# A change to a kernel

A Trainium2 kernel in raw Bass. Each change is traced through the code before it is run; then its result is given, and at the end why.

## The inputs

The reference program's inputs, by name, type and shape:

~~~text
x: float32 [4, 256, 128]
ctx_768: float32 [4, 512, 96]
g_xattn: float32 [1]
g_ffn: float32 [1]
L0_xattn_Wq: float32 [128, 128]
L0_xattn_bq: float32 [128]
L0_xattn_Wk: float32 [96, 128]
L0_xattn_bk: float32 [128]
L0_xattn_Wv: float32 [96, 128]
L0_xattn_bv: float32 [128]
L0_ffn_norm1_w: float32 [128]
L0_ffn_norm2_w: float32 [128]
L0_ffn_wq: float32 [128, 128]
L0_ffn_wk: float32 [128, 128]
L0_ffn_wv: float32 [128, 128]
L0_ffn_wo: float32 [128, 128]
L0_ffn_router_w: float32 [128, 8]
L0_ffn_sh_gate: float32 [128, 256]
L0_ffn_sh_up: float32 [128, 256]
L0_ffn_sh_down: float32 [256, 128]
L0_ffn_e_gate: float32 [8, 128, 256]
L0_ffn_e_up: float32 [8, 128, 256]
L0_ffn_e_down: float32 [8, 256, 128]
~~~

## The kernel

This version passes the check below. Parts that the changes do not touch are left out, as marked.

~~~python
from contextlib import ExitStack
import concourse.bass as bass
from concourse import mybir
ALU = mybir.AluOpType
ACT = mybir.ActivationFunctionType
AX_X = mybir.AxisListType.X
F32 = mybir.dt.float32
F32R = mybir.dt.float32r
I32 = mybir.dt.int32
P = 128
LN_EPS = 1e-5
RMS_EPS = 1e-6
LAG = 12
PV_LAG = LAG + 2
NSTACK = 3
M_STEPS = [("mT0", 8, 8), ("mT1", 16, 16)]
C_STEPS = [("uT0", 30, 30), ("uT1", 31, 31), ("cT", 33, 33), ("wo", 35, 35), ("square", 36, 36), ("h2", 37, 37),
           ("h2T", 40, 40), ("router", 42, 42)]
ROUTE_STEPS = [("route_exp1", 42, 42), ("route_top", 44, 44), ("route_exp2", 44, 44), ("route_weights", 45, 45)]
FIRST_STEPS = """f0 g0 xn0 f1 z0 q0 g1 s0 xn1 s1 p0 f2 q1 o0 p1 s2 g2 o1 s3 n0 p2 xn2 h0 o2 k0 p3 t0
                 q2 o3 s4 n1 w0 f3 s5 h1""".split()
MIXED_STEPS = {0: "p4", 1: "k1 g3", 2: "z1 o4", 3: "p5 xn3", 4: "o5", 5: "q3 n2", 6: "s6", 7: "h2 s7", 8: "p6 w1", 9: "k2 o6 z2 m0", 10: "p7",
               11: "o7", 12: "n3 m1", 14: "h3", 15: "m2 m3", 17: "k3", 18: "m4", 27: "c3", 31: "w2", 42: "m5 m6 m7 m8", 47: "w3"}
BANKS = {"turn": (0, 1, 6), "proj": (2, 3, 7), "sum": (4, 5), "misc": (4, 5)}
EARLY_AT = {47: 1, 62: 1}
EARLY_FROM, EARLY_EVERY = 64, 2
WARM = 11
NEP = 6
NRAW = 2
def bank_uses(kinds, uses):
    place, taken, count = {}, {}, {}
    for n, (kind, use) in enumerate(uses):
        bank = min(kinds[kind], key=lambda i: taken.get(i, i - 8))
        place[use] = (bank, count.get(bank, 0))
        taken[bank], count[bank] = n, count.get(bank, 0) + 1
    return place
def flamingo_block(nc, x_tiles, ctx_T, attn_w, ffn_w, expert_w, out, NB, L):
    D = x_tiles.shape[2]
    KROWS, _, LK = ctx_T.shape
    KD = attn_w.shape[1] - 3 * D - 3
    DC = KD - 1
    NEXP, _, EW = expert_w.shape
    NE = NEXP - 1
    FF = EW // 3
    NT = NB * L // P
    TB = L // P
    KC = LK // P
    DH = 8
    NH = D // DH
    NQ = NH // 4
    SCALE_X = float(D) ** -0.5
    SCALE_H = float(DH) ** -0.5
    NHEADS = NB * NH
    NG = NH // 2
    NSEL = 96
    groups = [range(0, 2), range(2, NB)]
    def step_of(text):
        return text.rstrip("0123456789"), int(text.lstrip("abcdefghijklmnopqrstuvwxyz"))
    fill_at, read_at = {}, {}
    for b in range(NB):
        steps = M_STEPS + C_STEPS + (ROUTE_STEPS if b % 2 else [])
        for step, fill, read in steps:
            fill_at.setdefault(16 * b + fill, []).append((step, b))
            read_at.setdefault(16 * b + read, []).append((step, b))
    SLOTS_A = max(read_at) + 1
    dense = [(0, 0), (0, 1)] + [(e, b) for b in range(2) for e in range(1, NEXP)]
    dense += [(e, b) for b in range(2, NB) for e in range(NEXP)]
    ND = len(dense)
    last_exp = NHEADS - 1 + LAG
    order = [step_of(text) for text in FIRST_STEPS]
    begun = 0
    tanh_items = []
    def item(n):
        return [("up", n)] + ([("down", n - 1)] if n else [])
    for i in range(SLOTS_A):
        order.append(("a", i))
        order += [step_of(text) for text in MIXED_STEPS.get(i, "").split()]
        if i in EARLY_AT or i >= EARLY_FROM and (i - EARLY_FROM) % EARLY_EVERY == 0:
            order += item(begun)
            if i <= last_exp:
# ... lines 81 to 86 left out
    for stage, i in order:
# ... lines 88 to 103 left out
        if stage == "a":
            if i < NHEADS:
                uses.append(("turn", ("max", i)))
            if 0 <= i - LAG < NHEADS:
                uses.append(("proj", ("exp", i - LAG)))
            if 0 <= i - PV_LAG < NHEADS and (i - PV_LAG) % 4 == 3:
                uses.append(("sum", ("pv", (i - PV_LAG) // 4)))
            for step, b in fill_at.get(i, []):
# ... lines 112 to 121 left out
    with ExitStack() as ctx:
        def sb(name, shape, dt=F32):
            return ctx.enter_context(nc.sbuf_tensor(name, shape, dt))
        def sem(name):
            return ctx.enter_context(nc.semaphore(name))
        banks = [ctx.enter_context(nc.psum_tensor(f"bank{i}", [P, 512], F32)) for i in range(8)]
        filled = [sem(f"filled{i}") for i in range(8)]
        emptied = [sem(f"emptied{i}") for i in range(8)]
        ident = sb("ident", [P, P])
        tg = sb("tg", [P, 2])
        attn_s = sb("attn_s", [P, 3 * D + KD + 3])
# ... lines 133 to 137 left out
        ffn_s = sb("ffn_s", [P, 4 * D + NE + 2])
        wqk = ffn_s[:, 0:2 * D].rearrange("k (i m) -> k i m", i=2)
        wv_s, wo_s = ffn_s[:, 2 * D:3 * D], ffn_s[:, 3 * D:4 * D]
        router_s = ffn_s[:, 4 * D:4 * D + NE]
        n1_s, n2_s = ffn_s[:, 4 * D + NE:4 * D + NE + 1], ffn_s[:, 4 * D + NE + 1:4 * D + NE + 2]
        router_pad = sb("router_pad", [D, P])
        xs = sb("xs", [P, NT, D])
        x1 = sb("x1", [P, NT, D])
        y = sb("y", [P, NT, D])
        early = sb("early", [P, 2 * NB * LK + 2 * LK + 2 * KC * P])
        ctxT = early[0:KROWS, 0:NB * LK].rearrange("p (b k) -> p b k", b=NB)
        vx = early[:, NB * LK:2 * NB * LK].rearrange("p (a d) -> p a d", d=D)
        probs = early[:, 2 * NB * LK:2 * NB * LK + 2 * LK].rearrange("p (n k) -> p n k", n=2)
        probsT = early[:, 2 * NB * LK + 2 * LK:].rearrange("p (n c t) -> p n c t", n=2, c=KC)
        silu = early[:, 0:2 * 2 * L].rearrange("p (n f) -> p n f", n=2)
        act_t = early[:, 4 * L:8 * L].rearrange("p (n f) -> p n f", n=2)
        qT = sb("qT", [P, NB, L])
        xnT = sb("xnT", [D, NB, L])
        bn6 = sb("bn6", [P, 2, NT, 6])
        mv = sb("mv", [P, 2, NT, 2])
        small = sb("small", [P, 12, NT])
        neg_half = sb("neg_half", [P, 2, TB])
        ms2 = sb("ms2", [P, NT])
        split = sb("split", [P, 2, 2, 2, L], F32R)
        vh = sb("vh", [P, 2 * TB, NH, 32])
        q_st = sb("q_st", [P, NSTACK, NG, L], F32R)
        k_st = sb("k_st", [P, NSTACK, NH, L], F32R)
        h2hl = split[:].rearrange("p n h q s -> p (n h q s)").rearrange("p (h s) -> p h s", h=2)
        h2hi, h2lo = h2hl[:, 0], h2hl[:, 1]
        mxs = sb("mxs", [P, 2, TB, NSEL])
        ep = sb("ep", [P, NEP, TB, L])
        u = early[:, 2 * NB * LK:2 * NB * LK + NQ * L].rearrange("p (g s) -> p g s", g=NQ)
        rden = sb("rden", [P, TB, NH])
        cn = sb("cn", [P, TB, NH, DH])
        cT = sb("cT", [D, L])
        h2 = sb("h2", [P, TB, D])
        h2T = early[:, 2 * NB * LK + NQ * L:2 * NB * LK + NQ * L + 2 * L].rearrange("p (n s) -> p n s", n=2)
        rt = sb("rt", [P, 12, NT, NE])
        rs = sb("rs", [P, 12, NT])
        widx = sb("widx", [P, NE])
        cw = sb("cw", [P, NT, NE])
        raw = sb("raw", [P, NRAW, 2, FF])
        down_s = sb("down_s", [P, 2, NEXP * D])
        whi, wlo = sb("whi", [D, NEXP * 2 * FF], F32R), sb("wlo", [D, NEXP * 2 * FF], F32R)
        warm = whi[:, (NEXP - 1) * 2 * FF:]
        ld_x = [sem(f"ld_x{i}") for i in range(2)]
        ld_ctx = [sem(f"ld_ctx{i}") for i in range(2)]
        ld_attn, ld_ffn = sem("ld_attn"), sem("ld_ffn")
        ld_raw, ld_down = [sem(f"ld_raw{e}") for e in range(NRAW)], [sem(f"ld_down{e}") for e in range(NEXP)]
        out_stored = sem("out_stored")
        pool_step, dve_step = sem("pool_step"), sem("dve_step")
        ident_ready, tg_ready, xb_ready = sem("ident_ready"), sem("tg_ready"), sem("xb_ready")
        router_ready, vh_ready, mxs_ready = sem("router_ready"), sem("vh_ready"), sem("mxs_ready")
        pads_ready, picks_ready = sem("pads_ready"), sem("picks_ready")
        stacked = [sem(f"stacked{b}") for b in range(NB)]
        xn_ready, hs_ready, hi_ready = sem("xn_ready"), sem("hs_ready"), sem("hi_ready")
        nb_ready = sem("nb_ready")
        norm1_in, norm1_out, norm2_in, norm2_out, norm3_out = (
            sem("norm1_in"), sem("norm1_out"), sem("norm2_in"), sem("norm2_out"), sem("norm3_out"))
        ms2_ready, h2_ready, h2s_ready, w_split = sem("ms2_ready"), sem("h2_ready"), sem("h2s_ready"), sem("w_split")
        tanh_ready, warm_ready, bqk_ready = sem("tanh_ready"), sem("warm_ready"), sem("bqk_ready")
        route_in, route_exp = sem("route_in"), sem("route_exp")
        def b_of(use):
            return banks[place[use][0]]
        def may_fill(eng, use):
            bank, before = place[use]
            if before:
                eng.wait_ge(emptied[bank], before)
        def full(use):
            return filled[place[use][0]]
        def is_full(eng, use):
            bank, before = place[use]
            eng.wait_ge(filled[bank], before + 1)
        def free(use):
            return emptied[place[use][0]]
        def is_read(eng, use):
            bank, before = place[use]
            eng.wait_ge(emptied[bank], before + 1)
        def k_slot(h):
            return (h % 2) * NG + h // 2
        block = ctx.enter_context(nc.Block())
        def load_expert(sp, e):
            if e >= NRAW:
                sp.wait_ge(w_split, e - NRAW + 1)
            sp.dma_start(raw[:, e % NRAW].rearrange("p k f -> p (k f)"),
                         expert_w[e, :, 0:2 * FF]).then_inc(ld_raw[e % NRAW], 16)
            sp.dma_start(down_s[:, :, e * D:(e + 1) * D],
                         expert_w[e, :, 2 * FF:3 * FF].rearrange("p (f d) -> p f d", f=2)).then_inc(ld_down[e], 16)
        def stack(eng, b, heads):
            s = b % NSTACK
            eng.wait_ge(hi_ready, b + 1)
            is_read(eng, ("qk2", b))
            if b >= NSTACK:
                is_full(eng, ("exp", NH * (b - NSTACK + 1) - 1))
            for p in heads:
                for a in range(2):
                    for c in range(2):
                        r = 32 * p + 16 * a + 8 * c
                        for qk, part, stack in ((0, a, q_st[r:r + 8, s]), (1, c, k_st[r:r + 8, s, p * NG:(p + 1) * NG])):
                            rows = split[64 * p:64 * p + 64, b % 2, part, qk, :].bitcast(F32)
                            eng.dma_start(stack.bitcast(F32), rows).then_inc(stacked[b], 16)
        @block.sync
        def _(sp):
            sp.dma_start(attn_s[:], attn_w).then_inc(ld_attn, 16)
            sp.dma_start(xs[:, 0:4], x_tiles[:, 0:4]).then_inc(ld_x[0], 16)
            sp.dma_start(ctxT[:, 0:1], ctx_T[:, 0:1]).then_inc(ld_ctx[0], 16)
            sp.dma_start(xs[:, 4:8], x_tiles[:, 4:8]).then_inc(ld_x[1], 16)
            sp.dma_start(ctxT[:, 1:4], ctx_T[:, 1:4]).then_inc(ld_ctx[1], 16)
            sp.dma_start(ffn_s[:], ffn_w).then_inc(ld_ffn, 16)
            for e in range(NRAW):
                load_expert(sp, e)
            stack(sp, 0, (0,))
            for b in range(1, NSTACK):
                stack(sp, b, (0, 1))
            for e in range(NRAW, 5):
                load_expert(sp, e)
            stack(sp, NSTACK, (0, 1))
            for e in range(5, NEXP):
                load_expert(sp, e)
            for b in range(NB):
                is_read(sp, ("down", max(n for n, it in enumerate(dense) if it[1] == b)))
                sp.dma_start(out[:, TB * b:TB * (b + 1)], x1[:, TB * b:TB * (b + 1)]).then_inc(out_stored, 16)
            sp.wait_ge(out_stored, 16 * NB)
        @block.gpsimd
        def _(pool):
            done = [0]
            def step(ins):
                done[0] += 1
                ins.then_inc(pool_step, 1)
                pool.wait_ge(pool_step, done[0])
            step(nc.gpsimd.memset(ident[:], 0.0))
            nc.gpsimd.affine_select(out=ident[:], in_=ident[:], compare_op=ALU.not_equal, fill=1.0, base=0,
                                    pattern=[[-1, P]], channel_multiplier=1).then_inc(ident_ready, 1)
            step(nc.gpsimd.memset(neg_half[:], -0.5))
            nc.gpsimd.memset(router_pad[:], 0.0).then_inc(pool_step, 1)
            for i in range(NE):
                last = nc.gpsimd.memset(widx[:, i:i + 1], float(NE - i))
            last.then_inc(pool_step, 1)
            done[0] += 2
            pool.wait_ge(ident_ready, 1)
            pool.wait_ge(pool_step, done[0])
            def norm1(b):
                ts = slice(b * TB, (b + 1) * TB)
                pool.wait_ge(norm1_in, b + 1)
                nc.gpsimd.tensor_tensor(small[:, 8, ts], small[:, 0, ts], neg_half[:, 0], ALU.pow).then_inc(norm1_out, 1)
            def norm2(b):
                ts = slice(b * TB, (b + 1) * TB)
                pool.wait_ge(norm2_in, b + 1)
                nc.gpsimd.tensor_tensor(small[:, 5:7, ts], small[:, 3:5, ts], neg_half[:], ALU.pow).then_inc(norm2_out, 1)
            def norm3(b):
                ts = slice(b * TB, (b + 1) * TB)
                pool.wait_ge(ms2_ready, TB * (b + 1))
                step(nc.gpsimd.tensor_scalar(small[:, 7, ts], ms2[:, ts], RMS_EPS, None, ALU.add))
                nc.gpsimd.tensor_tensor(small[:, 11, ts], small[:, 7, ts], neg_half[:, 0], ALU.pow).then_inc(norm3_out, 1)
            def clear_pads(s):
                words = k_st[:, s].bitcast(F32)
                step(nc.gpsimd.memset(words[0:32, NG:], 0.0))
                step(nc.gpsimd.memset(words[32:64, :NG], 0.0))
                picks = ident[64:NSEL, 64:64 + NH].rearrange("r (g p) -> r p g", p=2)
                for p in range(2):
                    if s > 0:
                        step(nc.gpsimd.tensor_copy(k_st[64:NSEL, s, p * NG:(p + 1) * NG, :],
                                                   picks[:, p].unsqueeze(2).broadcast_to([32, NG, L])))
                nc.gpsimd.memset(q_st[64:NSEL, s].bitcast(F32), 0.0).then_inc(pads_ready, 1)
                pool.wait_ge(pads_ready, s + 1)
            def clear_maxima(b):
                is_full(pool, ("exp", NH * (b - NSTACK + 1) - 1))
                pool.wait_ge(w_split, 5)
                nc.gpsimd.memset(q_st[64:NSEL, b % NSTACK].bitcast(F32), 0.0).then_inc(pads_ready, 1)
                pool.wait_ge(pads_ready, b + 1)
            def add_bias(b):
                pool.wait_ge(ld_x[b // 2], 16)
                pool.wait_ge(xn_ready, b + 1)
                xb = xs[:, b * TB:(b + 1) * TB, :]
                nc.gpsimd.tensor_tensor(xb, xb, bv_row.unsqueeze(1).broadcast_to([P, TB, D]),
                                        ALU.add).then_inc(xb_ready, 1)
            def split_weights(e):
                pool.wait_ge(ld_raw[e % NRAW], 16 * (e // NRAW + 1))
                if e == NEXP - 1:
                    is_full(pool, ("fold", 0))
                ws = slice(e * 2 * FF, (e + 1) * 2 * FF)
                words = raw[:, e % NRAW].rearrange("p k f -> p (k f)")
                step(nc.gpsimd.tensor_copy(whi[:, ws], words))
                nc.gpsimd.tensor_tensor(wlo[:, ws], words, whi[:, ws].bitcast(F32), ALU.subtract).then_inc(w_split, 1)
            def split_h2(b):
                is_read(pool, ("h2T", b))
                if b == 0:
                    pool.wait_ge(stacked[2], 256)
                    pool.wait_ge(stacked[3], 256)
                hs = slice(b * L, (b + 1) * L)
                step(nc.gpsimd.tensor_copy(h2hi[:, hs], h2T[:, b % 2, :]))
                nc.gpsimd.tensor_tensor(h2lo[:, hs], h2T[:, b % 2, :], h2hi[:, hs].bitcast(F32),
                                        ALU.subtract).then_inc(h2s_ready, 1)
            def tables():
                nc.gpsimd.memset(mxs[:], 0.0).then_inc(mxs_ready, 1)
                step(nc.gpsimd.memset(vh[:], 0.0))
                nc.gpsimd.memset(vh[:, :, :, DH:DH + 1], 1.0).then_inc(vh_ready, 1)
                pool.wait_ge(ld_ffn, 16)
                nc.gpsimd.tensor_copy(router_pad[:, 0:NE], router_s).then_inc(router_ready, 1)
            for stage, i in order:
                if stage == "f":
                    norm1(i)
                elif stage == "g":
                    if i == 0:
                        pool.wait_ge(ld_attn, 16)
                        pool.wait_ge(tg_ready, 1)
                        step(nc.gpsimd.tensor_scalar(bv_row, bv_row, tg[:, 0:1], None, ALU.mult))
                    add_bias(i)
                elif stage == "o" and i % TB == TB - 1:
                    norm2(i // TB)
                elif stage == "z":
                    if i > 0:
                        pool.wait_ge(norm1_out, 3)
                        pool.wait_ge(xb_ready, 3)
                        pool.wait_ge(norm2_out, 1)
                        pool.wait_ge(router_ready, 1)
                    clear_pads(i)
                elif stage == "t":
                    tables()
                elif stage == "m":
                    split_weights(i)
                elif stage == "c":
                    clear_maxima(i)
                elif stage == "a":
                    for kind, b in read_at.get(i, []):
                        if kind == "square":
                            norm3(b)
                        if kind == "h2T":
                            split_h2(b)
        @block.scalar
        def _(act):
            act.wait_ge(ld_attn, 16)
            nc.scalar.activation(tg[:], gates, ACT.Tanh).then_inc(tg_ready, 1)
            is_full(act, ("fold", 0))
            nc.scalar.copy(bqk_s[:], b_of(("fold", 0))[0:KD, P:P + 1]).then_inc(bqk_ready, 1)
            nc.scalar.copy(Wqk_s[:], b_of(("fold", 0))[:, 0:KD]).then_inc(free(("fold", 0)), 1)
            def copy_picks(s):
                picks = ident[64:NSEL, 64:64 + NH].rearrange("r (g p) -> r p g", p=2)
                for p in range(2):
                    nc.scalar.copy(k_st[64:NSEL, s, p * NG:(p + 1) * NG, :],
                                   picks[:, p].unsqueeze(2).broadcast_to([32, NG, L])).then_inc(picks_ready, 1)
            act.wait_ge(ident_ready, 1)
            copy_picks(0)
            def v_out(b):
                is_full(act, ("v", b))
                nc.scalar.copy(vx[:, b * KC:(b + 1) * KC, :].rearrange("p c d -> p (c d)"),
                               b_of(("v", b))[:]).then_inc(free(("v", b)), 1)
            def x_exp(i):
                act.wait_ge(nb_ready, i + 1)
                if i >= 2:
                    is_full(act, ("pT", i - 2))
                nc.scalar.activation(probs[:, i % 2, :], b_of(("s", i))[:], ACT.Exp, bias=small[:, 1, i:i + 1],
                                     scale=SCALE_X, accum_out=small[:, 2, i:i + 1]).then_inc(free(("s", i)), 1)
            def x_turned(i):
                is_full(act, ("pT", i))
                if i >= 2:
                    is_full(act, ("o", i - 2))
                nc.scalar.copy(probsT[:, i % 2].rearrange("p c t -> p (c t)"),
                               b_of(("pT", i))[:]).then_inc(free(("pT", i)), 1)
            def h_turned(b):
                is_full(act, ("hT", b))
                if b == 0:
                    act.wait_ge(ld_ffn, 16)
                nc.scalar.activation(xnT[:, b, :], b_of(("hT", b))[:, 0:L], ACT.Copy, scale=n1_s).then_inc(free(("hT", b)), 1)
            def qk_split(b):
                is_full(act, ("qk2", b))
                if b >= 2:
                    act.wait_ge(stacked[b - 2], 256)
                nc.scalar.copy(split[:, b % 2, 0].rearrange("p q s -> p (q s)"),
                               b_of(("qk2", b))[:]).then_inc(hi_ready, 1)
            def v_split(b):
                is_full(act, ("v2", b))
                if b == 0:
                    act.wait_ge(vh_ready, 1)
                if b >= 2:
                    is_full(act, ("pv", NQ * (b - 1) - 1))
                nc.scalar.copy(vh[:, b % 2 * TB:(b % 2 + 1) * TB, :, 0:DH],
                               b_of(("v2", b))[:, 0:TB * D].rearrange("p (t h d) -> p t h d", t=TB, h=NH)
                               ).then_inc(free(("v2", b)), 1)
            def misc(step, b):
                if step in ("mT0", "mT1"):
                    half = int(step[2])
                    use = ("mT", b, half)
                    is_full(act, use)
                    rows = b_of(use)[64:NSEL, 0:L].unsqueeze(1).broadcast_to([32, NG // 2, L])
                    nc.scalar.mul(q_st[64:NSEL, b % NSTACK, 4 * half:4 * half + 4, :], rows, -1.0).then_inc(free(use), 1)
                if step == "cT":
                    is_full(act, ("cT", b))
                    nc.scalar.copy(cT[:], b_of(("cT", b))[:, 0:L]).then_inc(free(("cT", b)), 1)
                if step == "square":
                    is_read(act, ("wo", b))
                    if b >= 1:
                        is_full(act, ("h2T", b - 1))
                    for j in range(TB):
                        i = b * TB + j
                        last = nc.scalar.activation(h2[:, j, :], y[:, i, :], ACT.Square, scale=float(D) ** -0.5,
                                                    accum_out=ms2[:, i:i + 1])
                        last.then_inc(ms2_ready, 1)
                if step == "h2T":
                    is_full(act, ("h2T", b))
                    if b >= 2:
                        act.wait_ge(h2s_ready, b - 1)
                    nc.scalar.activation(h2T[:, b % 2, :], b_of(("h2T", b))[:, 0:L], ACT.Copy,
                                         scale=n2_s).then_inc(free(("h2T", b)), 1)
                g = b // 2
                ts = slice(4 * g, 4 * g + 4)
                if step == "route_exp1":
                    act.wait_ge(route_in, 2 * g + 1)
                    nc.scalar.activation(rt[:, 3, ts, :], rt[:, 2, ts, :], ACT.Exp).then_inc(route_exp, 1)
                if step == "route_exp2":
                    act.wait_ge(route_in, 2 * g + 2)
                    nc.scalar.activation(rs[:, 7, ts], rs[:, 6, ts], ACT.Exp).then_inc(route_exp, 1)
            def a_slot(slot):
                n = slot - LAG
                if 0 <= n < NHEADS:
                    is_full(act, ("exp", n))
                    if n >= NEP:
                        is_full(act, ("pv", (n - NEP) // 4))
                    nc.scalar.activation(ep[:, n % NEP].rearrange("p t s -> p (t s)"), b_of(("exp", n))[:],
                                         ACT.Exp, scale=SCALE_H).then_inc(free(("exp", n)), 1)
                n = slot - PV_LAG - 1
                if 0 <= n < NHEADS and n % 4 == 3:
                    g = n // 4
                    is_full(act, ("pv", g))
                    if g >= NQ:
                        for j in range(TB):
                            is_full(act, ("uT", g // NQ - 1, j))
                    nc.scalar.copy(u[:, g % NQ, :], b_of(("pv", g))[:, 0:L]).then_inc(free(("pv", g)), 1)
                for step, b in read_at.get(slot, []):
                    misc(step, b)
            def dense_up(n):
                is_full(act, ("gate", n))
                if n >= 2:
                    is_read(act, ("up", n - 2))
                if n in tanh_items:
                    nc.scalar.activation(silu[:, n % 2], b_of(("gate", n))[:], ACT.Tanh, scale=0.5).then_inc(tanh_ready, 1)
                else:
                    nc.scalar.activation(silu[:, n % 2], b_of(("gate", n))[:],
                                         ACT.Silu).then_inc(free(("gate", n)), 1)
# ... lines 477 to 496 left out
        def _(dve):
            done = [0]
            def step(ins):
                done[0] += 1
                ins.then_inc(dve_step, 1)
                dve.wait_ge(dve_step, done[0])
            def norm_stats(k, b, src):
                for i in range(b * TB, (b + 1) * TB):
                    last = nc.vector.bn_stats(bn6[:, k, i, :], src[:, i, :])
                    last.then_inc(dve_step, 1)
                done[0] += TB
                dve.wait_ge(dve_step, done[0])
                for i in range(b * TB, (b + 1) * TB):
                    last = nc.vector.bn_aggr(mv[:, k, i, :], bn6[:, k, i, :])
                    last.then_inc(dve_step, 1)
                done[0] += TB
                dve.wait_ge(dve_step, done[0])
            def first_stats(b):
                dve.wait_ge(ld_x[b // 2], 16)
                norm_stats(0, b, xs)
                ts = slice(b * TB, (b + 1) * TB)
                nc.vector.tensor_scalar(small[:, 0, ts], mv[:, 0, ts, 1], LN_EPS, None, ALU.add).then_inc(norm1_in, 1)
            def first_norm(b):
                dve.wait_ge(norm1_out, b + 1)
                for i in range(b * TB, (b + 1) * TB):
                    last = nc.vector.tensor_scalar(y[:, i, :], xs[:, i, :], mv[:, 0, i, 0:1], small[:, 8, i:i + 1],
                                                   ALU.subtract, ALU.mult)
                last.then_inc(xn_ready, 1)
            def xn_turn(b):
                is_full(dve, ("xnT", b))
                nc.vector.tensor_copy(xnT[:, b, :], b_of(("xnT", b))[:, 0:L]).then_inc(free(("xnT", b)), 1)
            def q_bias(b):
                if b == 0:
                    dve.wait_ge(bqk_ready, 1)
                is_full(dve, ("q", b))
                nc.vector.tensor_scalar(qT[0:KD, b, :], b_of(("q", b))[0:KD, 0:L], bqk_s[:], None,
                                        ALU.add).then_inc(free(("q", b)), 1)
            def second_stats(b):
                ts = slice(b * TB, (b + 1) * TB)
                norm_stats(1, b, x1)
                step(nc.vector.tensor_scalar(small[:, 3, ts], mv[:, 1, ts, 1], LN_EPS, None, ALU.add))
                step(nc.vector.reciprocal(small[:, 0, ts], small[:, 3, ts]))
                step(nc.vector.tensor_tensor(small[:, 4, ts], mv[:, 1, ts, 1], small[:, 0, ts], ALU.mult))
                nc.vector.tensor_scalar(small[:, 4, ts], small[:, 4, ts], RMS_EPS, None, ALU.add).then_inc(norm2_in, 1)
            def second_norm(b):
                dve.wait_ge(norm2_out, b + 1)
                for i in range(b * TB, (b + 1) * TB):
                    last = nc.vector.tensor_scalar(y[:, i, :], x1[:, i, :], mv[:, 1, i, 0:1], small[:, 5, i:i + 1],
                                                   ALU.subtract, ALU.mult)
                    last.then_inc(dve_step, 1)
                done[0] += TB
                dve.wait_ge(dve_step, done[0])
                for i in range(b * TB, (b + 1) * TB):
                    last = nc.vector.tensor_scalar(xs[:, i, :], y[:, i, :], small[:, 6, i:i + 1], None, ALU.mult)
                last.then_inc(hs_ready, 1)
            def x_max(i):
                is_full(dve, ("s", i))
                step(nc.vector.reduce_max(small[:, 7, i:i + 1], b_of(("s", i))[:], AX_X))
                nc.vector.tensor_scalar(small[:, 1, i:i + 1], small[:, 7, i:i + 1], -SCALE_X, None,
                                        ALU.mult).then_inc(nb_ready, 1)
            def x_out(i):
# ... lines 558 to 561 left out
                step(nc.vector.tensor_scalar(small[:, 10, i:i + 1], small[:, 9, i:i + 1], tg[:, 0:1], None, ALU.mult))
                dve.wait_ge(xb_ready, i // TB + 1)
                is_full(dve, ("o", i))
                nc.vector.scalar_tensor_tensor(out=x1[:, i, :], in0=b_of(("o", i))[:, 0:D],
# ... lines 566 to 571 left out
            def qk_rest(b):
                dve.wait_ge(hi_ready, b + 1)
                is_full(dve, ("qk2", b))
                nc.vector.tensor_tensor(split[:, b % 2, 1].rearrange("p q s -> p (q s)"), b_of(("qk2", b))[:],
                                        split[:, b % 2, 0].rearrange("p q s -> p (q s)").bitcast(F32),
                                        ALU.subtract).then_inc(free(("qk2", b)), 1)
            def routing(kind, g):
# ... lines 579 to 581 left out
                def spread(col):
                    return rs[:, col, ts].unsqueeze(2).broadcast_to(wide)
                lg, d1, ex, pr, eq, key, oh1, p2, oh2 = (rt[:, c, ts, :] for c in (1, 2, 3, 4, 5, 6, 7, 8, 9))
                order = widx[:].unsqueeze(1).broadcast_to(wide)
                if kind == "router":
                    is_read(dve, ("router", groups[g][-1]))
# ... lines 588 to 615 left out
            def misc(kind, b):
                ts = slice(b * TB, (b + 1) * TB)
                if kind in ("uT0", "uT1"):
# ... lines 619 to 621 left out
                    step(nc.vector.reciprocal(rden[:, j, :], heads[:, :, DH]))
                    if b >= 1 and j == 0:
                        is_full(dve, ("cT", b - 1))
                    nc.vector.tensor_tensor(cn[:, j], heads[:, :, 0:DH],
                                            rden[:, j, :].unsqueeze(2).broadcast_to([P, NH, DH]),
                                            ALU.mult).then_inc(free(("uT", b, j)), 1)
                if kind == "wo":
# ... lines 629 to 633 left out
                    step(nc.vector.scalar_tensor_tensor(out=xb, in0=yb, scalar=tg[:, 1:2], in1=xb,
                                                        op0=ALU.mult, op1=ALU.add))
                if kind == "h2":
                    dve.wait_ge(norm3_out, b + 1)
                    for j in range(TB):
                        i = b * TB + j
                        last = nc.vector.tensor_scalar(h2[:, j, :], y[:, i, :], small[:, 11, i:i + 1], None, ALU.mult)
                    last.then_inc(h2_ready, 1)
                if kind == "router":
# ... lines 643 to 649 left out
            def a_slot(slot):
                n = slot
                if n < NHEADS:
                    half, h = n // 8, n % NH
                    if n == 0:
                        dve.wait_ge(mxs_ready, 1)
                    if n % 8 == 0 and half >= 2:
                        is_full(dve, ("mT", (half - 2) // 2, half % 2))
                    is_full(dve, ("max", n))
                    nc.vector.tensor_reduce(mxs[:, half % 2, :, 64 + h:65 + h],
                                            b_of(("max", n))[:].rearrange("p (t s) -> p t s", t=TB),
                                            AX_X, ALU.max).then_inc(free(("max", n)), 1)
                for kind, b in read_at.get(slot, []):
                    misc(kind, b)
            def dense_up(n):
# ... lines 665 to 673 left out
                if n in tanh_items:
                    nc.vector.scalar_tensor_tensor(out=out_t, in0=gated, scalar=0.5, in1=b_of(up)[:],
                                                   op0=ALU.mult, op1=ALU.mult).then_inc(free(up), 1)
                else:
                    nc.vector.tensor_tensor(out_t, gated, b_of(up)[:], ALU.mult).then_inc(free(up), 1)
            def dense_down(n):
                e, b = dense[n]
                is_full(dve, ("down", n))
                for j in range(TB):
                    i = TB * b + j
                    c = tg[:, 1:2] if e == 0 else cw[:, i, e - 1:e]
                    last = nc.vector.scalar_tensor_tensor(out=x1[:, i, :], in0=b_of(("down", n))[:, j * D:(j + 1) * D],
                                                          scalar=c, in1=x1[:, i, :], op0=ALU.mult, op1=ALU.add)
                last.then_inc(free(("down", n)), 1)
                is_read(dve, ("down", n))
# ... lines 689 to 713 left out
        def _(pe):
            def written(use):
                is_read(pe, use)
            def xn_turn(b):
                pe.wait_ge(xn_ready, b + 1)
                may_fill(pe, ("xnT", b))
                for j in range(TB):
                    last = pe.transpose(b_of(("xnT", b))[:, j * P:(j + 1) * P], y[:, b * TB + j, :], ident[:])
                last.then_inc(full(("xnT", b)), 1)
            def q_proj(b):
# ... lines 724 to 735 left out
            def x_scores(i):
                b = i // TB
                if i % TB == 0:
                    written(("q", b))
                may_fill(pe, ("s", i))
                pe.matmul(b_of(("s", i))[:], qT[0:KD, b, (i % TB) * P:(i % TB + 1) * P], ctxT[0:KD, b, :],
                          start=True, stop=True).then_inc(full(("s", i)), 1)
            def x_turn(i):
                written(("s", i))
                may_fill(pe, ("pT", i))
                for c in range(KC):
                    last = pe.transpose(b_of(("pT", i))[:, c * P:(c + 1) * P], probs[:, i % 2, c * P:(c + 1) * P], ident[:])
                last.then_inc(full(("pT", i)), 1)
            def x_out(i):
                written(("pT", i))
                written(("v", i // TB))
                may_fill(pe, ("o", i))
                for c in range(KC):
                    last = pe.matmul(b_of(("o", i))[:, 0:D], probsT[:, i % 2, c, :], vx[:, (i // TB) * KC + c, :],
                                     start=(c == 0), stop=(c == KC - 1))
                last.then_inc(full(("o", i)), 1)
            def h_turn(b):
                pe.wait_ge(hs_ready, b + 1)
                may_fill(pe, ("hT", b))
                for j in range(TB):
                    last = pe.transpose(b_of(("hT", b))[:, j * P:(j + 1) * P], xs[:, b * TB + j, :], ident[:])
                last.then_inc(full(("hT", b)), 1)
            def qk_proj(b):
                written(("hT", b))
                if b == 0:
                    pe.wait_ge(ld_ffn, 16)
                may_fill(pe, ("qk2", b))
                for i in range(2):
                    last = pe.matmul(b_of(("qk2", b))[:, i * L:(i + 1) * L], wqk[:, i, :], xnT[:, b, :],
                                     start=True, stop=True)
                last.then_inc(full(("qk2", b)), 1)
            def v2_proj(b):
                written(("hT", b))
                may_fill(pe, ("v2", b))
                for j in range(TB):
                    last = pe.matmul(b_of(("v2", b))[:, j * D:(j + 1) * D], xnT[:, b, j * P:(j + 1) * P], wv_s,
                                     start=True, stop=True)
                last.then_inc(full(("v2", b)), 1)
            def misc(step, b):
                if step in ("mT0", "mT1"):
                    half = int(step[2])
                    use = ("mT", b, half)
                    is_read(pe, ("max", NH * b + 8 * half + 7))
                    may_fill(pe, use)
                    for j in range(TB):
                        last = pe.transpose(b_of(use)[0:NSEL, j * P:(j + 1) * P], mxs[:, half, j, :], ident[:])
                    last.then_inc(full(use), 1)
                if step in ("uT0", "uT1"):
                    j = int(step[2])
                    is_read(pe, ("pv", NQ * (b + 1) - 1))
                    may_fill(pe, ("uT", b, j))
                    for g in range(NQ):
                        last = pe.transpose(b_of(("uT", b, j))[:, g * P:(g + 1) * P], u[:, g, j * P:(j + 1) * P],
                                            ident[:])
                    last.then_inc(full(("uT", b, j)), 1)
                if step == "cT":
                    for j in range(TB):
                        written(("uT", b, j))
                    may_fill(pe, ("cT", b))
                    for j in range(TB):
                        last = pe.transpose(b_of(("cT", b))[:, j * P:(j + 1) * P], cn[:, j].rearrange("p h d -> p (h d)"),
                                            ident[:])
                    last.then_inc(full(("cT", b)), 1)
                if step == "wo":
                    written(("cT", b))
                    may_fill(pe, ("wo", b))
                    for j in range(TB):
                        last = pe.matmul(b_of(("wo", b))[:, j * D:(j + 1) * D], cT[:, j * P:(j + 1) * P], wo_s,
                                         start=True, stop=True)
                    last.then_inc(full(("wo", b)), 1)
                if step == "h2T":
                    pe.wait_ge(h2_ready, b + 1)
                    may_fill(pe, ("h2T", b))
                    for j in range(TB):
                        last = pe.transpose(b_of(("h2T", b))[:, j * P:(j + 1) * P], h2[:, j, :], ident[:])
                    last.then_inc(full(("h2T", b)), 1)
                if step == "router":
                    is_read(pe, ("h2T", b))
                    if b == 0:
                        pe.wait_ge(router_ready, 1)
                    may_fill(pe, ("router", b))
                    for j in range(TB):
                        last = pe.matmul(b_of(("router", b))[:, j * P:(j + 1) * P], h2T[:, b % 2, j * P:(j + 1) * P],
                                         router_pad[:], start=True, stop=True)
                    last.then_inc(full(("router", b)), 1)
            def a_slot(slot):
                n = slot
                if n < NHEADS:
                    b, h = n // NH, n % NH
                    if n == 0:
                        pe.wait_ge(picks_ready, 2)
                    if h == 0:
                        pe.wait_ge(pads_ready, b + 1)
                        pe.wait_ge(stacked[b], 256)
                    may_fill(pe, ("max", n))
                    for j in range(TB):
                        last = pe.matmul(b_of(("max", n))[:, j * L:(j + 1) * L],
                                         q_st[0:NSEL, b % NSTACK, h // 2, j * P:(j + 1) * P],
                                         k_st[0:NSEL, b % NSTACK, k_slot(h), :], start=True, stop=True)
                    last.then_inc(full(("max", n)), 1)
                n = slot - LAG
                if 0 <= n < NHEADS:
                    b, h = n // NH, n % NH
                    if h % 8 == 0:
                        written(("mT", b, h // 8))
                    may_fill(pe, ("exp", n))
                    for j in range(TB):
                        last = pe.matmul(b_of(("exp", n))[:, j * L:(j + 1) * L],
                                         k_st[0:NSEL, b % NSTACK, k_slot(h), j * P:(j + 1) * P],
                                         q_st[0:NSEL, b % NSTACK, h // 2, :], start=True, stop=True)
                    last.then_inc(full(("exp", n)), 1)
                n = slot - PV_LAG
                if 0 <= n < NHEADS and n % 4 == 3:
                    b, g = n // NH, n // 4
                    is_read(pe, ("exp", n - 1))
                    is_read(pe, ("exp", n))
                    written(("v2", b))
                    may_fill(pe, ("pv", g))
                    for j in range(TB):
                        for m in range(4 * g, 4 * g + 4):
                            r = 32 * (m % 4)
                            last = pe.matmul(b_of(("pv", g))[r:r + 32, 0:L], vh[:, b % 2 * TB + j, m % NH, :],
                                             ep[:, m % NEP, j, :], start=(j == 0), stop=(j == TB - 1),
                                             tile_position=(0, r))
                    last.then_inc(full(("pv", g)), 1)
                for step, b in fill_at.get(slot, []):
                    misc(step, b)
            def dense_up(n):
                e, b = dense[n]
                pe.wait_ge(w_split, e + 1)
                pe.wait_ge(h2s_ready, b + 1)
                hs = slice(b * L, (b + 1) * L)
                for i, use in ((0, ("gate", n)), (1, ("up", n))):
                    may_fill(pe, use)
                    for k in range(2):
                        bank = b_of(use)[:, k * L:(k + 1) * L]
                        fs = slice(((2 * e + i) * 2 + k) * P, ((2 * e + i) * 2 + k + 1) * P)
                        pe.matmul(bank, whi[:, fs], h2hi[:, hs], start=True, stop=False)
                        pe.matmul(bank, whi[:, fs], h2lo[:, hs], start=False, stop=False)
                        last = pe.matmul(bank, wlo[:, fs], h2hi[:, hs], start=False, stop=True)
                    last.then_inc(full(use), 1)
            def dense_down(n):
                e, b = dense[n]
                is_read(pe, ("up", n))
                pe.wait_ge(ld_down[e], 16)
                may_fill(pe, ("down", n))
                for j in range(TB):
                    for f in range(2):
                        last = pe.matmul(b_of(("down", n))[:, j * D:(j + 1) * D],
                                         act_t[:, n % 2, f * L + j * P:f * L + (j + 1) * P],
                                         down_s[:, f, e * D:(e + 1) * D], start=(f == 0), stop=(f == 1))
                last.then_inc(full(("down", n)), 1)
# ... lines 893 to 923 left out
def kernel(**inputs):
# ... lines 925 to 930 left out
    NB, L, D = x.shape
    NE = get["ffn_router_w"].shape[1]
    f32 = x.dtype
    def rows(a):
        return np.broadcast_to(a.reshape(1, -1), (D, a.size))
    def whole(a):
        return np.concatenate([a, np.zeros((D - a.shape[0], a.shape[1]), f32)])
    def by_parity(w):
        return w.reshape(D, 8, 2, 8).transpose(0, 2, 3, 1).reshape(D, D)
# ... lines 940 to 944 left out
    def expert(gate, up, down):
        return np.concatenate([gate, up, down.reshape(2, D, D).transpose(1, 0, 2).reshape(D, 2 * D)], 1)
# ... lines 947 to 958 left out
    args = [nc.dram_tensor(k, a.shape, _mybir.dt.from_np(a.dtype), kind="ExternalInput").ap() for k, a in arrays.items()]
    out = nc.dram_tensor("out_0_dram", arrays["x_tiles"].shape, _mybir.dt.from_np(f32), kind="ExternalOutput").ap()
# ... lines 961 to 964 left out
~~~

## The check

Each version is built for the chip and then run in the instruction-level simulator with its race detector on. The run must end, and the outputs must be finite and agree with the reference within bounds. A version can fail by a data race, a semaphore race, a deadlock, NaN or inf, wrong values, a read of memory that it has not written, or a refusal by the build. The simulator fills memory that was never written with NaN and refuses most reads of bytes that still belong to an earlier tile. The race detector takes semaphore waits and drains, with what follows from them, as order. Queue order serves between TensorE's matmuls and transposes, except in the row-tile case below; on another engine it does not order a compute instruction's write after an earlier compute instruction's read, whatever the distance. It also counts as data races, when nothing orders them, two engines on one PSUM bank and 32-partition quadrant, reads included; two matmuls from different row tiles of one tiling mode into one bank and quadrant; and two Pool instructions in which different Q7 cores both read or both write the same 16 partitions, the cores being counted from each operand's start partition. A wait on an engine's compute instruction covers its earlier compute instructions. Most reads of SBUF or PSUM bytes last written under another tensor's name are refused, padding included.

## Change 1, to the kernel above

~~~diff
--- before.py
+++ after.py
@@ -19,7 +19,7 @@
 ROUTE_STEPS = [("route_exp1", 42, 42), ("route_top", 44, 44), ("route_exp2", 44, 44), ("route_weights", 45, 45)]
 FIRST_STEPS = """f0 g0 xn0 f1 z0 q0 g1 s0 xn1 s1 p0 f2 q1 o0 p1 s2 g2 o1 s3 n0 p2 xn2 h0 o2 k0 p3 t0
                  q2 o3 s4 n1 w0 f3 s5 h1""".split()
-MIXED_STEPS = {0: "p4", 1: "k1 g3", 2: "z1 o4", 3: "p5 xn3", 4: "o5", 5: "q3 n2", 6: "s6", 7: "h2 s7", 8: "p6 w1", 9: "k2 o6 z2 m0", 10: "p7",
+MIXED_STEPS = {0: "p4", 1: "k1 g3", 2: "o4", 3: "p5 xn3", 4: "o5", 5: "q3 n2", 6: "s6", 7: "h2 s7", 8: "p6 w1", 9: "k2 o6 m0", 10: "p7",
                11: "o7", 12: "n3 m1", 14: "h3", 15: "m2 m3", 17: "k3", 18: "m4", 27: "c3", 31: "w2", 42: "m5 m6 m7 m8", 47: "w3"}
 BANKS = {"turn": (0, 1, 6), "proj": (2, 3, 7), "sum": (4, 5), "misc": (4, 5)}
 EARLY_AT = {47: 1, 62: 1}
@@ -189,6 +189,7 @@
         ident_ready, tg_ready, xb_ready = sem("ident_ready"), sem("tg_ready"), sem("xb_ready")
         router_ready, vh_ready, mxs_ready = sem("router_ready"), sem("vh_ready"), sem("mxs_ready")
         pads_ready, picks_ready = sem("pads_ready"), sem("picks_ready")
+        padded = [sem(f"padded{s}") for s in range(NSTACK)]
         stacked = [sem(f"stacked{b}") for b in range(NB)]
         xn_ready, hs_ready, hi_ready = sem("xn_ready"), sem("hs_ready"), sem("hi_ready")
         nb_ready = sem("nb_ready")
@@ -236,6 +237,12 @@
                         for qk, part, stack in ((0, a, q_st[r:r + 8, s]), (1, c, k_st[r:r + 8, s, p * NG:(p + 1) * NG])):
                             rows = split[64 * p:64 * p + 64, b % 2, part, qk, :].bitcast(F32)
                             eng.dma_start(stack.bitcast(F32), rows).then_inc(stacked[b], 16)
+        def copy_pads(sp, s):
+            words, maxima = k_st[:].bitcast(F32), q_st[:].bitcast(F32)
+            sp.dma_start(words[0:32, s, NG:], words[0:32, 0, NG:]).then_inc(padded[s], 16)
+            sp.dma_start(words[32:64, s, :NG], words[32:64, 0, :NG]).then_inc(padded[s], 16)
+            sp.dma_start(words[64:NSEL, s], words[64:NSEL, 0]).then_inc(padded[s], 16)
+            sp.dma_start(maxima[64:NSEL, s], maxima[64:NSEL, 0]).then_inc(padded[s], 16)
         @block.sync
         def _(sp):
             sp.dma_start(attn_s[:], attn_w).then_inc(ld_attn, 16)
@@ -247,7 +254,10 @@
             for e in range(NRAW):
                 load_expert(sp, e)
             stack(sp, 0, (0,))
+            sp.wait_ge(picks_ready, 2)
+            sp.wait_ge(pads_ready, 1)
             for b in range(1, NSTACK):
+                copy_pads(sp, b)
                 stack(sp, b, (0, 1))
             for e in range(NRAW, 5):
                 load_expert(sp, e)
@@ -293,18 +303,13 @@
                 words = k_st[:, s].bitcast(F32)
                 step(nc.gpsimd.memset(words[0:32, NG:], 0.0))
                 step(nc.gpsimd.memset(words[32:64, :NG], 0.0))
-                picks = ident[64:NSEL, 64:64 + NH].rearrange("r (g p) -> r p g", p=2)
-                for p in range(2):
-                    if s > 0:
-                        step(nc.gpsimd.tensor_copy(k_st[64:NSEL, s, p * NG:(p + 1) * NG, :],
-                                                   picks[:, p].unsqueeze(2).broadcast_to([32, NG, L])))
                 nc.gpsimd.memset(q_st[64:NSEL, s].bitcast(F32), 0.0).then_inc(pads_ready, 1)
                 pool.wait_ge(pads_ready, s + 1)
             def clear_maxima(b):
                 is_full(pool, ("exp", NH * (b - NSTACK + 1) - 1))
                 pool.wait_ge(w_split, 5)
                 nc.gpsimd.memset(q_st[64:NSEL, b % NSTACK].bitcast(F32), 0.0).then_inc(pads_ready, 1)
-                pool.wait_ge(pads_ready, b + 1)
+                pool.wait_ge(pads_ready, b - NSTACK + 2)
             def add_bias(b):
                 pool.wait_ge(ld_x[b // 2], 16)
                 pool.wait_ge(xn_ready, b + 1)
@@ -346,11 +351,8 @@
                 elif stage == "o" and i % TB == TB - 1:
                     norm2(i // TB)
                 elif stage == "z":
-                    if i > 0:
-                        pool.wait_ge(norm1_out, 3)
-                        pool.wait_ge(xb_ready, 3)
-                        pool.wait_ge(norm2_out, 1)
-                        pool.wait_ge(router_ready, 1)
+                    pool.wait_ge(norm1_out, 2)
+                    pool.wait_ge(xb_ready, 1)
                     clear_pads(i)
                 elif stage == "t":
                     tables()
@@ -830,7 +832,10 @@
                     if n == 0:
                         pe.wait_ge(picks_ready, 2)
                     if h == 0:
-                        pe.wait_ge(pads_ready, b + 1)
+                        if 1 <= b < NSTACK:
+                            pe.wait_ge(padded[b], 64)
+                        else:
+                            pe.wait_ge(pads_ready, b // NSTACK + 1)
                         pe.wait_ge(stacked[b], 256)
                     may_fill(pe, ("max", n))
                     for j in range(TB):
~~~

### Trace

1. The hunks in order.
   - MIXED_STEPS loses `z1` at slot 2 and `z2` at slot 9, so `clear_pads` runs only for `z0`.
   - `padded` adds three semaphores (NSTACK = 3).
   - `copy_pads(sp, s)` adds four DMAs from slot 0 of `k_st` and `q_st` into slot s, each adding 16 to `padded[s]`.
   - The sync queue waits `picks_ready` 2 and `pads_ready` 1, then issues `copy_pads(1)`, `stack(1)`, `copy_pads(2)`, `stack(2)`.
   - `clear_pads` loses its picks copy for s > 0; `clear_maxima` waits `b - NSTACK + 2`.
   - The "z" stage waits `norm1_out` 2 and `xb_ready` 1 in place of the four i > 0 waits.
   - PE at h == 0 waits `padded[b]` 64 for b = 1, 2, and `pads_ready` `b // NSTACK + 1` otherwise.

2. Sizes. `ctxT[:, 1:4]` gives NB = 4. TB = 2, L = 256, D = 128, NH = 16, NG = 8 and NHEADS = 64 fit `by_parity` and the slot tables. No buffer is added, so space does not change. The printed semaphores come to well under the 256 that the Trainium skill gives per core, of which some are reserved, even with three more.

3. Counts on `pads_ready`. It rises at `clear_pads(0)` (to 1) and at `clear_maxima(3)` (to 2). The pool wait after the first is `s + 1` = 1, and after the second 3 - 3 + 2 = 2. PE waits 0 // 3 + 1 = 1 for b = 0 and 3 // 3 + 1 = 2 for b = 3. The sync queue waits 1. Only Pool increments it, in order, so every value has one meaning. `padded[s]` receives 4 × 16 = 64 and PE waits 64, the full sum.

4. Does the pool deadlock at `z0`? The order is `f0 g0 xn0 f1 z0`. Before `z0` Pool has issued `norm1(0)`, `add_bias(0)` and `norm1(1)`, which raise `norm1_out` to 2 and `xb_ready` to 1. Both waits are met by Pool's own earlier instructions.

5. Do later Pool instructions lose order with the removed waits? Memsets that start at partition 32 or 64 put core 0 on partitions another core owns in a full-width operation. Inside `clear_pads(0)` the two `step` memsets are each waited for, and `pads_ready` 1 is waited for after the third. The next such operation is `clear_maxima(3)` at slot 27, after `pool.wait_ge(w_split, 5)`. The fifth increment is the subtract of `m4` at slot 18, and no printed Pool work lies between 18 and 27 (the first `norm3` is at slot 36). That wait covers the earlier ones, so the Pool side closes.

6. Legality of the DMAs. `words[0:32, s, NG:]` is 32 partitions by 8 × 256 words, with partitions in dim 0 alone and equal shapes and dtype on both sides. Plain copies from the SP queue in SBUF are allowed. Source bytes: rows 0:32 with NG: and rows 32:64 with :NG are the two memsets of `clear_pads(0)`; `k_st[64:96, 0]` is `copy_picks(0)`, whose two copies raise `picks_ready` to 2; `q_st[64:96, 0]` is the last memset of `clear_pads(0)`. The sync waits cover all of them, so nothing unwritten is read.

7. Are the destinations ordered with their users? PE's slot 16 waits `padded[1]` 64 before the first matmul on stack 1. ACT's later write of `q_st[64:NSEL, 1, ...]` for b = 1 at slot 24 follows PE's transposes, which follow that wait. Slot 32 does the same for b = 2 with `padded[2]`. `stack` writes other rows and columns of these slots. This direction closes.

8. Who overwrites the sources while the DMAs may still read them? For `k_st` slot 0, `stack(3)` writes rows 0:32 with :NG and rows 32:64 with NG:, disjoint from the pads; no one rewrites the picks. For `q_st[64:96, 0]` there is a writer: ACT's `nc.scalar.mul(q_st[64:NSEL, b % NSTACK, 4 * half:4 * half + 4, :], rows, -1.0)`. With b = 0, half = 0 it runs at slot 8 and writes groups 0 to 3 of slot 0; half = 1 at slot 16 writes groups 4 to 7. The DMA `sp.dma_start(maxima[64:NSEL, s], maxima[64:NSEL, 0])` reads all eight groups.

9. Is the slot-8 write ordered after the read in `copy_pads(1)`? ACT waits `is_full(act, ("mT", 0, 0))`. PE's transposes there wait `is_read(pe, ("max", 7))`, which needs matmuls 0 to 7; those waited for `pads_ready` 1, `picks_ready` 2 and `stacked[0]` 256. None involves `padded[1]`, first waited for at PE's slot 16. The `stacked[0]` DMAs on the sync queue were issued before `copy_pads(1)`, so their completion says nothing about it. ACT's `qk_split(2)` waits `stacked[0]` and `qk_split(3)`, at slot 17, waits `stacked[1]`. Nothing printed orders the read before the slot-8 write. ACT lines 477 to 496 are left out, but the diff puts no `padded` wait there.

10. The same for `copy_pads(2)`. It is issued after `stack(1)`, which waits `hi_ready` 2 and the reading of `("qk2", 1)` from `k1` at slot 1. Its completion is first waited for by PE at slot 32 as `padded[2]`. The ACT writes at slots 8 and 16 precede that, so both are unordered with its read. The Pool memset of `q_st[64:96, 0]` in `clear_maxima(3)` at slot 27 waits for `("exp", 15)` and `w_split` 5, not `padded[2]`, so it is a third unordered writer.

11. Could completion of `stack(1)` imply the copy, at least for slot 16? The Trainium skill's DMA page says that DMAs on one queue are not ordered by it and that completion is not FIFO per issuing engine. In any case the slot-8 write comes before any wait on `stacked[1]`.

12. What would it cost in values? A late copy would carry -max of sample 0 into slot 1 or 2, where `("max", n)` matmuls of that sample expect zeros. That is possible on some schedules and comes behind the unordered pair itself.

13. Weighing. Counts, Pool order, legality and the destination side hold. The source of the zero rows in `q_st` slot 0 is live: ACT's maxima writes at slots 8 and 16 and Pool's clear at slot 27 have no wait on the copies that read it. This holds whatever the timing, since the detector goes by waits. The forecast is a data race between a `copy_pads` read of `q_st[64:96, 0]` and a later write to it, most likely ACT's `nc.scalar.mul` of `mT0` for b = 0.

Verdict before the run: it fails with a data race (chance of passing: 4 in 100).

### Result

The version failed with a data race.

~~~text
RaceCondition: Single-core race (core 0)
WRITE(q_st) without proper synchronization with prior op READ(q_st) that updates padded1 to 64, but this WRITE only waited on padded1 >= 0. The prior op is SDMA packets on HWDGE queue of SP (qSPDynamicHW) engines 0,1,2,3,4,5,6,7,8,9,10,11,12,13,14,15 (#21 on engine 0).
Prior Instruction I-77 :  SP DMACopy out=[dt.float32@q_st_set+395264:[[6144, 32], [1, 2048]]] in=[dt.float32@q_st_set+393216:[[6144, 32], [1, 2048]]] queue=qSPDynamicHW mode=Copy oob_is_err=True cce_op=AluOpType.bypass single_packet=False ant_dge_precooked=False  update:S[padded1]+=16
Current Instruction I-389 : ACT Activation wait:S[filled4]>=5 out=[dt.float32r@q_st_set+393216:[[6144, 32], [1, 1024]]] in=[dt.float32@bank4_set+32768:[[512, 32], [0, 4], [1, 256]], 0, -1, 0] func=ActivationFunctionType.Identity  update:S[emptied4]++1
~~~

## Trying a fix

Steps 8 and 9 found it: I-77 is `copy_pads(1)` reading `q_st` slot 0 (393216), I-389 is ACT's `mT0` write, which waited on `padded1 >= 0`. Zeros need an unchanging source, `words[0:32, 0, NG:]`; this also cures step 10's `copy_pads(2)` and Pool pairs without extra waits.

~~~diff
--- before.py
+++ after.py
@@ -243,5 +243,5 @@
             sp.dma_start(words[32:64, s, :NG], words[32:64, 0, :NG]).then_inc(padded[s], 16)
             sp.dma_start(words[64:NSEL, s], words[64:NSEL, 0]).then_inc(padded[s], 16)
-            sp.dma_start(maxima[64:NSEL, s], maxima[64:NSEL, 0]).then_inc(padded[s], 16)
+            sp.dma_start(maxima[64:NSEL, s], words[0:32, 0, NG:]).then_inc(padded[s], 16)
         @block.sync
         def _(sp):
~~~

The new source has the same 32 by 8 by 256 shape, is zeroed before `pads_ready` 1, and is never rewritten: `stack` fills only `:NG` on rows 0 to 31. No copy now reads `q_st`, so its slot 0 writers are free. Each `padded[s]` still reaches 64, and no wait or buffer is added. The remaining risk is a second race hidden by the first, perhaps in left-out lines; the printed Pool order and destination side close. Chance of passing: 88 in 100.

The patched version passed the check.

The run confirms that the patched version passes the check; it was not run on a chip. The patch cures the fault: the zero rows now come from `words[0:32, 0, NG:]`, which no printed line rewrites after `pads_ready` 1. It adds no wait and keeps every part of the change, with all four copies per slot. In the printed lines no other copy of `copy_pads` has a source that is rewritten. The text before the patch counts Pool pairs among the faults it cures; Pool's clear at slot 27 was in fact ordered after both copies, as the hindsight shows, so the patch cures ACT's pairs alone.

## Why change 1 failed

The deciding rule, from the check, is that a write after an earlier read on another queue needs a path of semaphore waits that shows that the read is over. In the kernel before the change Pool memset the zero rows of each slot of `q_st` itself, so no DMA read the maxima rows of slot 0, and ACT's write there had no such read to wait for.

On a chip the fault is real too: the Trainium skill's DMA page shows data to have landed only by the full completion increment, and no wait holds ACT's write back until the copy has read, so a late copy could carry sample 0's negated maxima into slot 1. For a query of a head they are one shift over all keys, which cancels in the division by the sum in `rden` except for rounding, or where `exp` overflows or underflows. Wrong outputs are therefore possible but not certain, and were not run.

The trace in hindsight. The forecast before the first run was right. Step 9 decided it, finding no `padded[1]` wait before the slot-8 write.
Step 13 is false in saying that the writes at slots 8 and 16 and the clear at slot 27 "have no wait on the copies that read it". PE's `pe.wait_ge(padded[b], 64)` for b = 1 at slot 16 precedes the `mT1` transposes and the `("exp", 15)` matmuls, so the slot-16 write and the clear are ordered after `copy_pads(1)`. The slot-16 write is unordered with `copy_pads(2)`, as step 10 says.
Step 10 is false in calling Pool's clear "a third unordered writer", and step 13 repeats it. The clear follows the split of expert 4, which waits `ld_raw[0]` 48. The sync queue issues that load after `copy_pads(2)`, and by the DMA page's rule for the number of engines its 128 partitions take all 16 engines, the ones that the message names for `copy_pads(1)`, whose copies have the same shape. Within one ring a later packet's write comes after an earlier packet's read, so the clear comes after the reads of both copies.
The pairs of ACT's writes with `copy_pads(2)` are not in the message. They are absent from the patched version, where no copy reads `q_st`.

To carry over. When a fill is replaced by DMA copies from a live buffer, check that each later writer of the source is ordered after the copies' reads, by a wait on their completion or on something that follows those reads, as well as the readers of the destination; or copy from bytes that nothing rewrites.
